# A change to a kernel

A Trainium2 kernel in raw Bass. Each change is traced through the code before it is run; then its result is given, and at the end why.

## The inputs

From the reference program:

~~~python
kernel_name = 'mk_gnn_preln_d4_gnn_r32_11d26d'
~~~

The reference program's inputs, by name, type and shape:

~~~text
x: float32 [3125, 128]
src: int32 [103125]
dst: int32 [103125]
edge_attr_32: float32 [103125, 32]
edge_weight: float32 [103125]
L0_gnn_W1: float32 [128, 288]
L0_gnn_b1: float32 [128]
L0_gnn_W2: float32 [128, 128]
L0_gnn_b2: float32 [128]
L0_gnn_Wu: float32 [128, 128]
L0_gnn_bu: float32 [128]
L0_gnn_gamma: float32 [128]
L0_gnn_beta: float32 [128]
L1_gnn_W1l: float32 [256, 128]
L1_gnn_W1r: float32 [256, 128]
L1_gnn_b1: float32 [256]
L1_gnn_W2l: float32 [48, 256]
L1_gnn_W2r: float32 [48, 256]
L1_gnn_b2: float32 [48]
L1_gnn_W3l: float32 [128, 48]
L1_gnn_W3r: float32 [128, 48]
L1_gnn_b3: float32 [128]
L2_gnn_Wl: float32 [3, 128, 128]
L2_gnn_bl: float32 [3, 128]
L2_gnn_Wr: float32 [3, 128, 128]
L3_gnn_W1: float32 [128, 128]
L3_gnn_b1: float32 [128]
L3_gnn_W2: float32 [128, 128]
L3_gnn_b2: float32 [128]
~~~

## The kernel

This version passes the check below. Parts that the changes do not touch are left out, as marked.

~~~python
import math
from contextlib import ExitStack
import concourse.bass as bass
from concourse import mybir
F32 = mybir.dt.float32
F16 = mybir.dt.float16
BF16 = mybir.dt.bfloat16
F8 = mybir.dt.float8e4
I32 = mybir.dt.int32
ALU = mybir.AluOpType
ACT = mybir.ActivationFunctionType
AX = mybir.AxisListType
# ... lines 13 to 64 left out
GT = 4
G = (NT + GT - 1) // GT
# ... lines 67 to 78 left out
def tiles_of(c):
    return range(FIRST_TILE[c], FIRST_TILE[c + 1])
# ... lines 81 to 91 left out
def group_ap(dram, c):
    t0, t1 = tiles_of(c)[0], tiles_of(c)[-1] + 1
    return dram[t0 * P:t1 * P, :].rearrange("(t p) f -> p t f", p=P)
# ... lines 95 to 112 left out
KEPT = 256
def share_buffers(nc, d):
    top = Carver(d["arena"])
    top.at = H_FIRST - SHARED // 2
    for name, shape, dt in (
# ... lines 118 to 122 left out
            ("per_dst", [P, PAIR, 2, PCOLS], F32)):
# ... lines 124 to 146 left out
    before = [k for k in range(g % SLOTS_P, g + 1, SLOTS_P) if not SLOTS_P <= k < SLOTS_P + AHEAD_P]
# ... lines 148 to 160 left out
def prepare(nc, new, d):
# ... lines 162 to 178 left out
    before = early("before", [P, PARTS_OF_ROW, PWINS], F16)
# ... lines 180 to 198 left out
    b1 = one_strip(d, at + 3, 2 * KEPT + 2048, [P, D], F32)
# ... lines 200 to 211 left out
    hl = sb("pq_parts", [P, 3, GT, 2, 2, D], F16)
# ... lines 213 to 224 left out
    w_c = sb("w_c", [ED, D], F32)
    w_sq = sb("w_sq", [D, 3 * D], F32)
    stats = sb("stats", [P, NT, 6], F32)
    mv = sb("mv", [P, NT, 2], F32)
    std = sb("std", [P, NT], F32)
    rstd = sb("rstd", [P, NT], F32)
    ones_h = sb("ones_h", [P, 1], F16)
    ea_trash = sb("ea_trash", [P, GE], F16)
    per_dst = d["s_per_dst"]
    assert sb.at <= H_FIRST - SHARED // 2
    def in_spans(row):
        return row.rearrange("p (q e) -> p q e", e=SPAN)
    dst_in, edges_in, w_in, blocks_in = new("dst_in"), new("edges_in"), new("wab_in"), new("blocks_in")
    x_in = [new(f"x_in{c}") for c in range(G)]
    pool_step, dve_step = new("pool_step"), new("prep_dve")
    firsts, begun, rows_psum, rows_ready, rows_in = (new("firsts"), new("begun"), new("rows_psum"),
                                                     new("rows_ready"), new("rows_in"))
    start_cols = new("start_cols")
    adj_recs, adj_stored, pair_starts, pair_rows = (new("adj_recs"), new("adj_stored"), new("pair_starts"),
                                                    new("pair_rows"))
    rows_keyed, field_psum, field_act, field_dve = (new("rows_keyed"), new("field_psum"), new("field_act"),
                                                    new("field_dve"))
    ends_psum, part_nos, groups_of = new("ends_psum"), new("part_nos"), new("groups_of")
    rel_ready, src_ready, block_psum = new("rel_ready"), new("src_ready"), new("block_psum")
    per_dst_ready, zeroed, w_squared, w_sums, w_rooted = (new("per_dst_ready"), new("zeroed"), new("w_squared"),
                                                          new("w_sums"), new("w_rooted"))
    varied, stded, normed, h_ready = new("varied"), new("stded"), new("normed"), new("h_ready")
    ht_psum, ht_sb, pq_psum = new("ht_psum"), new("ht_sb"), new("pq_psum")
    p_out, q_out, parts_hi, parts_lo = new("p_out"), new("q_out"), new("parts_hi"), new("parts_lo")
    h_stored, pq_stored, phl_stored = new("h_stored"), *([new(f"{name}_stored{k}") for k in range(3)]
                                                         for name in ("pq", "phl"))
    agg_cleared, w_c_in, w_hi, w_split, src_of_ready, sides = (new("agg_cleared"), new("w_c_in"), new("w_hi"),
                                                               new("w_split"), new("src_of_ready"), new("sides"))
    stored, rel_of_ready = new("prep_stored"), new("rel_of_ready")
    def normalise(dve, step, c):
        t0, t1 = tiles_of(c)[0], tiles_of(c)[-1] + 1
        dve.wait_ge(stded, c + 1)
        step(nc.vector.reciprocal(rstd[:, t0:t1], std[:, t0:t1]))
        for t in tiles_of(c):
            last = nc.vector.tensor_scalar(x[:, t, :], x[:, t, :], mv[:, t, 0:1], rstd[:, t:t + 1],
                                           ALU.subtract, ALU.mult)
        last.then_inc(normed, 1)
    def twice(bank, m):
        return bank.rearrange("p (k e o) -> p k e o", k=4, o=1)[:, :, 0:m, :].broadcast_to([P, 4, m, 2])
    def product_of(c):
        return psum[:, 2 + 2 * (c % 2):4 + 2 * (c % 2), :].rearrange("p b f -> p (b f)")[
            :, 0:len(tiles_of(c)) * 2 * D].rearrange("p (t a f) -> p t a f", a=2, f=D)
    def sync(sp):
        for dst, src in ((dst_i, d["dst"][0:EPAD]), (nxt_i, d["dst"][1:EPAD + 1])):
            sp.dma_start(dst, src.rearrange("(p q e) -> p q e", p=P, e=SPAN)).then_inc(dst_in, 16)
        sp.dma_start(src_i[:, :], d["src"][0:EPAD].rearrange("(p c) -> p c", p=P)).then_inc(edges_in, 16)
        sp.dma_start(w_sb, d["w"][0:EPAD].rearrange("(p q e) -> p q e", p=P, e=SPAN)).then_inc(edges_in, 16)
        for c in range(G):
            t = slice(tiles_of(c)[0], tiles_of(c)[-1] + 1)
            sp.dma_start(x[:, t], group_ap(d["x"], c)).then_inc(x_in[c], 16)
            if c == 1:
                sp.dma_start(w_ab[:, 0:D], d["L0_W1"][0:D, :]).then_inc(w_in, 16)
                sp.dma_start(w_ab[:, D:2 * D], d["L0_W1"][D:2 * D, :]).then_inc(w_in, 16)
                sp.dma_start(w_c[:, :], d["L0_W1"][2 * D:2 * D + ED, :]).then_inc(w_in, 16)
                sp.dma_start(b1[:, :], d["L0_b1"].rearrange("(a f) -> a f", a=1).broadcast_to([P, D])
                             ).then_inc(w_in, 16)
        for k in range(2):
            sp.dma_start(w_c2[k * ED:(k + 1) * ED, :], d["L0_W1"][2 * D:2 * D + ED, :]).then_inc(w_c_in, 16)
        for out, src in ((dst_b, d["dst"][0:EPAD]), (src_b, d["src"])):
            sp.dma_start(out[:, :, :], src.rearrange("(i p e) -> p i e", p=BR, e=P)).then_inc(blocks_in, 16)
        sp.wait_ge(adj_recs, 1)
        sp.dma_start(d["adj_rec"][0:EPAD, :].rearrange("(p c) k -> p c k", p=P), adj_rec[:, :, :]
                     ).then_inc(adj_stored, 16)
        sp.wait_ge(zeroed, 1)
        sp.dma_start(d["adj_rec"][EPAD:EPAD + P, :], zeros[:, 0:2].bitcast(F16)).then_inc(adj_stored, 16)
        sp.dma_start(d["QHL"][0:EDGE, :], zeros[0:EDGE, 0:P].bitcast(F16)).then_inc(stored, 16)
        for c in range(G):
            t = slice(tiles_of(c)[0], tiles_of(c)[-1] + 1)
            n, k = len(tiles_of(c)), c % 3
            if c == 3:
                sp.wait_ge(start_cols, 1)
                for q in range(2):
                    sp.dma_start(ea[:, q], d["ea_quads"][q]).then_inc(ea_in[q], 16)
            if c == 5:
# ... lines 304 to 311 stand in the diff
            sp.dma_start(group_ap(d["Q"], c), pq[:, k, 0:n, 1]).then_inc(pq_stored[k], 16)
            sp.dma_start(group_ap(d["h0"], c), x[:, t]).then_inc(h_stored, 16)
        sp.wait_ge(adj_stored, 32)
        sp.wait_ge(h_stored, 16 * G)
        for k in range(3):
            sp.wait_ge(pq_stored[k], 48 * len(range(k, G, 3)))
        sp.wait_ge(stored, 16 * 2)
    def gpsimd(pool):
        steps = [0]
        def step(ins):
            steps[0] += 1
            ins.then_inc(pool_step, 1)
            pool.wait_ge(pool_step, steps[0])
        nc.gpsimd.iota(first[:, :], [[PAIR, PWINS]], base=0, channel_multiplier=0,
                       allow_small_or_imprecise_dtypes=True).then_inc(firsts, 1)
        nc.gpsimd.memset(ones_h[:, :], 1.0).then_inc(firsts, 1)
        nc.gpsimd.iota(first_col[:, :], [[PAIR * P, PCOLS]], base=0, channel_multiplier=PAIR,
                       allow_small_or_imprecise_dtypes=True).then_inc(firsts, 1)
        nc.gpsimd.memset(zeros[:, :], 0.0).then_inc(zeroed, 1)
        nc.gpsimd.iota(part_i[:, :], [[0, 1]], base=0, channel_multiplier=1,
                       allow_small_or_imprecise_dtypes=True).then_inc(part_nos, 1)
        nc.gpsimd.iota(slot_no[:, :], [[1, P]], base=0, channel_multiplier=0,
                       allow_small_or_imprecise_dtypes=True).then_inc(part_nos, 1)
        nc.gpsimd.tensor_copy(ident_h[:, :], ident[:, :]).then_inc(part_nos, 1)
        nc.gpsimd.iota(group_i[:, 0, :], [[BR, BT]], base=0, channel_multiplier=1,
                       allow_small_or_imprecise_dtypes=True).then_inc(groups_of, 1)
        nc.gpsimd.memset(out_sum[:, :], 0.0).then_inc(groups_of, 1)
        nc.gpsimd.iota(band_no[:, :], [[0, 1]], base=-2 * ED, channel_multiplier=1,
                       allow_small_or_imprecise_dtypes=True).then_inc(agg_cleared, 1)
        nc.gpsimd.iota(iota_band[:, :], [[1, BAND]], base=0, channel_multiplier=0,
                       allow_small_or_imprecise_dtypes=True).then_inc(agg_cleared, 1)
        nc.gpsimd.iota(iota_lo[:, :], [[1, P]], base=0, channel_multiplier=0,
                       allow_small_or_imprecise_dtypes=True).then_inc(agg_cleared, 1)
        nc.gpsimd.iota(iota_key[:, :], [[1, PKEY]], base=0, channel_multiplier=0,
                       allow_small_or_imprecise_dtypes=True).then_inc(agg_cleared, 1)
        nc.gpsimd.memset(minus_most[:, :], -COUNT_MOST).then_inc(agg_cleared, 1)
        nc.gpsimd.memset(d["agg_all"][:, :], 0.0).then_inc(agg_cleared, 1)
        pool.wait_ge(rows_ready, 1)
        for col in range(PCOLS):
            nc.gpsimd.indirect_dma_start(
                dst_rows[:, col, :], None, d["dst"][0:EPAD].rearrange("(r c) -> r c", c=SPAN),
                bass.IndirectOffsetOnAxis(ap=row_i[:, col:col + 1], axis=0)).then_inc(rows_in, 16)
        pool.wait_ge(adj_stored, 32)
        pool.wait_ge(pair_starts, 1)
        for col in range(PCOLS):
            nc.gpsimd.indirect_dma_start(
                rows[:, col].rearrange("p e k -> p (e k)"), None, d["adj_rec"],
                bass.IndirectOffsetOnAxis(ap=start_i[:, col:col + 1], axis=0)).then_inc(pair_rows, 16)
        pool.wait_ge(w_split, 1)
        pool.wait_ge(start_cols, 1)
        nc.gpsimd.tensor_copy(node_side[0:2 * ED, :, :], w_parts[:, :].rearrange(
            "p (a f) -> p a f", a=1).broadcast_to([2 * ED, BANDS_HELD, 2 * D])).then_inc(sides, 1)
        for k in range(3):
            pool.wait_ge(phl_stored[k], 16 * len(range(k, G, 3)))
        pool.wait_ge(src_of_ready, 2)
    def vector(dve):
        steps = [0]
        def step(ins):
            steps[0] += 1
            ins.then_inc(dve_step, 1)
            dve.wait_ge(dve_step, steps[0])
        def search():
            dve.wait_ge(firsts, 3)
            dve.wait_ge(dst_in, 32)
            step(nc.vector.tensor_copy(begins[:, :], dst_i[:, :, 0]))
            for q in range(PARTS_OF_ROW):
                last = nc.vector.tensor_scalar(before[:, q, :], first[:, :], begins[:, q:q + 1], None, ALU.is_gt)
            last.then_inc(begun, 1)
        def edge_fields():
            dve.wait_ge(edges_in, 32)
            nc.vector.tensor_scalar(in_spans(low_i[:, :]), dst_i, WRAP - 1, None, ALU.bitwise_and)
            nc.vector.tensor_scalar(in_spans(adj_rec[:, :, A_W1]), w_sb, UP, None, ALU.mult)
            nc.vector.tensor_scalar(lo_i[:, :], src_i[:, :], P - 1, None, ALU.bitwise_and)
            step(nc.vector.tensor_scalar(hi_i[:, :], src_i[:, :], 7, None, ALU.logical_shift_right))
            dve.wait_ge(rows_psum, 1)
            step(nc.vector.tensor_scalar(row_of[:, :], psum[:, 7, 0:PCOLS], 1.0, 0.0, ALU.subtract, ALU.max))
            nc.vector.tensor_copy(row_i[:, :], row_of[:, :]).then_inc(rows_ready, 1)
        def adj_fields():
            nc.vector.tensor_copy(adj_rec[:, :, A_LO], lo_i[:, :])
# ... lines 391 to 422 left out
        def add_bias(c):
            n, k = len(tiles_of(c)), c % 3
            dve.wait_ge(pq_psum, c + 1)
            if c >= 3:
                dve.wait_ge(pq_stored[k], 48 * (c // 3))
                dve.wait_ge(phl_stored[k], 16 * (c // 3))
            rows_of_b = b1[:, :].rearrange("p (a f) -> p a f", a=1).broadcast_to([P, n, D])
            nc.vector.tensor_tensor(pq[:, k, 0:n, 1], product_of(c)[:, :, 1], rows_of_b, ALU.add
                                    ).then_inc(q_out, 1)
        def low_parts(c):
            n, k = len(tiles_of(c)), c % 3
            dve.wait_ge(parts_hi, c + 1)
            for a in range(2):
                last = nc.vector.scalar_tensor_tensor(
                    out=hl[:, k, 0:n, a, 1], in0=pq[:, k, 0:n, a], scalar=S_MSG, in1=hl[:, k, 0:n, a, 0],
                    op0=ALU.mult, op1=ALU.subtract)
            last.then_inc(parts_lo, 1)
# ... lines 440 to 451 left out
            step(nc.vector.tensor_scalar(part_i[:, :], part_i[:, :], WRAP // PAIR - 1, None, ALU.bitwise_and))
            step(nc.vector.tensor_scalar(base[:, :], part_i[:, :], float(PKEY), None, ALU.mult))
            step(nc.vector.tensor_scalar(past, past, OUTSIDE, base[:, 0:1], ALU.mult, ALU.subtract))
            dve.wait_ge(pair_rows, 16 * PCOLS)
            step(nc.vector.tensor_tensor(rows[:, :, :, A_KEY], rows[:, :, :, A_KEY], past, ALU.add))
            dve.sem_inc(rows_keyed, 1)
        def spread(c):
            dve.wait_ge(x_in[c], 16)
            for t in tiles_of(c):
                last = nc.vector.bn_stats(stats[:, t, :], x[:, t, :])
            step(last)
            for t in tiles_of(c):
                last = nc.vector.bn_aggr(mv[:, t, :], stats[:, t, :])
            last.then_inc(varied, 1)
        def low_weights():
            dve.wait_ge(w_hi, 1)
            nc.vector.scalar_tensor_tensor(out=w_parts[:, D:2 * D], in0=w_c2[:, :], scalar=S_W,
                                           in1=w_parts[:, 0:D], op0=ALU.mult, op1=ALU.subtract
                                           ).then_inc(w_split, 1)
        def ea_low(q):
            dve.wait_ge(hi_done, q + 1)
            nc.vector.scalar_tensor_tensor(out=ea_lo[:, q], in0=ea[:, q], scalar=S_EA, in1=ea_hi[:, q],
                                           op0=ALU.mult, op1=ALU.subtract).then_inc(lo_done, 1)
        search()
        edge_fields()
        spread(0)
        spread(1)
        normalise(dve, step, 0)
        spread(2)
        normalise(dve, step, 1)
        spread(3)
        normalise(dve, step, 2)
        dve.wait_ge(w_in, 64)
        add_bias(0)
        spread(4)
        normalise(dve, step, 3)
        low_parts(0)
        adj_fields()
        add_bias(1)
        spread(5)
        normalise(dve, step, 4)
        low_parts(1)
        starts()
        add_bias(2)
        spread(6)
        normalise(dve, step, 5)
        low_parts(2)
        add_bias(3)
        normalise(dve, step, 6)
        low_parts(3)
        bands()
        add_bias(4)
        low_parts(4)
        add_bias(5)
        low_parts(5)
        low_weights()
        add_bias(6)
        row_lengths()
        low_parts(6)
        dve.wait_ge(block_psum, 1)
        half = BLOCKS // 2
        for i in range(2):
            at = slice(i * half, (i + 1) * half)
            nc.vector.tensor_copy(d["src_of"][:, at], psum[:, i, 0:half]).then_inc(src_of_ready, 1)
        row_fields()
        ea_low(0)
        for n, col in enumerate(range(1, PCOLS, 2)):
            dve.wait_ge(field_psum, col + 1)
            nc.vector.tensor_copy(d["fields"][:, :, col * P:(col + 1) * P, :], twice(psum[:, 4 + col % 4, :], P)
                                  ).then_inc(field_dve, 1)
        ea_low(1)
    def scalar(act):
        def copy_p(c):
            n, k = len(tiles_of(c)), c % 3
            act.wait_ge(q_out, c + 1)
            if c >= 3:
                act.wait_ge(pq_stored[k], 48 * (c // 3))
                act.wait_ge(phl_stored[k], 16 * (c // 3))
            nc.scalar.copy(pq[:, k, 0:n, 0], product_of(c)[:, :, 0]).then_inc(p_out, 1)
        def high_parts(c):
# ... lines 532 to 537 stand in the diff
            nc.scalar.activation(std[:, t0:t0 + n], mv[:, t0:t0 + n, 1], ACT.Sqrt,
                                 bias=d["eps"][:, 0:1]).then_inc(stded, 1)
        def relued(c):
            t0, n = tiles_of(c)[0], len(tiles_of(c))
            act.wait_ge(normed, c + 1)
            nc.scalar.activation(x[:, t0:t0 + n], x[:, t0:t0 + n], ACT.Relu).then_inc(h_ready, 1)
        def copy_ht(c):
            n = len(tiles_of(c))
            act.wait_ge(ht_psum, c + 1)
            if c >= 2:
                act.wait_ge(pq_psum, c - 1)
            nc.scalar.copy(hT[:, c % 2, 0:n * P], psum[:, c % 2, 0:n * P]).then_inc(ht_sb, 1)
        def ea_high(q):
            act.wait_ge(ea_in[q], 16)
            nc.scalar.activation(ea_hi[:, q], ea[:, q], ACT.Copy, scale=S_EA).then_inc(hi_done, 1)
            if q:
                act.wait_ge(squared, q)
            nc.scalar.activation(ea_trash[:, :], ea[:, q], ACT.Square, accum_out=ea_sq[:, q:q + 1]
                                 ).then_inc(squared, 1)
        rooted(0)
        rooted(1)
        relued(0)
        rooted(2)
        relued(1)
        copy_ht(0)
        for c in range(G):
            if c + 3 < G:
                rooted(c + 3)
            if c + 2 < G:
                relued(c + 2)
            if c + 1 < G:
# ... lines 569 to 577 stand in the diff
        ea_high(1)
        act.wait_ge(w_sums, 1)
        nc.scalar.activation(norms[:, 0:3 * D], psum[:, 6, 0:3 * D], ACT.Sqrt).then_inc(w_rooted, 1)
        half = BLOCKS // 2
        act.wait_ge(block_psum, 2)
        for i in range(2):
            at = slice(i * half, (i + 1) * half)
            nc.scalar.copy(d["rel_of"][:, at, :], psum[:, 2 + i, 0:half].rearrange(
                "p (a e) -> p a e", e=1).broadcast_to([P, half, 2])).then_inc(rel_of_ready, 1)
        for col in range(0, PCOLS, 2):
            act.wait_ge(field_psum, col + 1)
            m = min(P, J * PAIRS - col * P)
            nc.scalar.copy(d["fields"][:, :, col * P:col * P + m, :], twice(psum[:, 4 + col % 4, :], m)
                           ).then_inc(field_act, 1)
    def tensor(pe):
        pe.wait_ge(begun, 1)
        for col in range(PCOLS):
            for q in range(PARTS_OF_ROW):
                last = nc.tensor.matmul(psum[:, 7, col:col + 1], before[:, q, col * P:(col + 1) * P],
                                        ones_h[:, 0:1], start=(q == 0), stop=(q == PARTS_OF_ROW - 1))
        last.then_inc(rows_psum, 1)
        pe.wait_ge(w_in, 64)
        def transposes(c):
            pe.wait_ge(h_ready, c + 1)
            if c >= 2:
                pe.wait_ge(ht_sb, c - 1)
            for i, t in enumerate(tiles_of(c)):
                last = nc.tensor.transpose(psum[:, c % 2, i * P:(i + 1) * P], x[:, t, :], ident[:, :])
            last.then_inc(ht_psum, 1)
        transposes(0)
        for c in range(G):
            if c + 1 < G:
                transposes(c + 1)
            pe.wait_ge(ht_sb, c + 1)
            if c >= 2:
                pe.wait_ge(p_out, c - 1)
                pe.wait_ge(q_out, c - 1)
            if c == G - 2:
                pe.wait_ge(start_cols, 1)
                pe.wait_ge(rows_ready, 1)
                nc.tensor.matmul(psum[:, 7, 0:PCOLS], d["next_part"][:, :], start_col[:, 0:PCOLS], start=True,
                                 stop=False)
                nc.tensor.matmul(psum[:, 7, 0:PCOLS], d["first_part"][:, :], start_col[:, 1:PCOLS + 1],
                                 start=False, stop=True).then_inc(ends_psum, 1)
            for i in range(len(tiles_of(c))):
                out = psum[:, 2 + 2 * (c % 2) + i // 2, (i % 2) * 2 * D:(i % 2 + 1) * 2 * D]
                last = nc.tensor.matmul(out, hT[:, c % 2, i * P:(i + 1) * P], w_ab[:, :], start=True, stop=True)
            last.then_inc(pq_psum, 1)
        pe.wait_ge(ht_sb, G)
        pe.wait_ge(src_ready, 1)
        for i in range(BT):
            last = nc.tensor.transpose(psum[:, i // 4, (i % 4) * BR:(i % 4 + 1) * BR], src_f[:, i, :],
                                       ident[0:BR, 0:BR])
        last.then_inc(block_psum, 1)
        pe.wait_ge(p_out, G)
        pe.wait_ge(q_out, G)
        pe.wait_ge(part_nos, 3)
        for i in range(BT):
            last = nc.tensor.matmul(psum[:, 2 + i // 4, (i % 4) * BR:(i % 4 + 1) * BR], rel_b[:, i, :],
                                    ident_h[0:BR, 0:BR], start=True, stop=True)
        last.then_inc(block_psum, 1)
        pe.wait_ge(w_squared, 1)
        nc.tensor.matmul(psum[:, 6, 0:2 * D], ones[:, :], w_sq[:, 0:2 * D], start=True, stop=True)
        nc.tensor.matmul(psum[:, 6, 2 * D:3 * D], ones[0:ED, :], w_sq[0:ED, 2 * D:3 * D], start=True,
                         stop=True).then_inc(w_sums, 1)
        pe.wait_ge(rows_keyed, 1)
        pe.wait_ge(start_cols, 2)
        for col in range(PCOLS):
            if col == 2:
                pe.wait_ge(w_rooted, 1)
            if col >= 4:
                if col % 2:
                    pe.wait_ge(field_dve, (col - 4) // 2 + 1)
                else:
                    pe.wait_ge(field_act, (col - 4) // 2 + 1)
            for k in range(4):
                last = nc.tensor.matmul(psum[:, 4 + col % 4, k * P:(k + 1) * P], rows[:, col, :, k],
                                        ident_h[:, :], start=True, stop=True)
            last.then_inc(field_psum, 1)
    d.update(
        rows=rows, past=past, w_slot=w_slot, w_half=w_half, bad=bad, bad_rows=bad_rows, dst_i=dst_i, nxt_i=nxt_i,
        w_sb=w_sb, rel_b=rel_b, out_of=out_of, length=length, sums=sums, out_sum=out_sum, most=most, norms=norms,
        b1_rows=b1, per_dst=per_dst, per_dst_ready=per_dst_ready, agg_cleared=agg_cleared, sides=sides,
        w_rooted=w_rooted, field_act=field_act, field_dve=field_dve, rel_of_ready=rel_of_ready, h_stored=h_stored, w_in=w_in)
    return sync, gpsimd, vector, scalar, tensor
def edge_pass(nc, new, d, prepared):
    NS, NPRE, NAB = 3, 2, BANDS_HELD
    prepare_sync, prepare_gpsimd, prepare_vector, prepare_scalar, prepare_tensor = prepared
    with ExitStack() as ctx:
        carve = d["carve"]
        carve.at = -(-NT * NCOL // 2 // 32) * 32
        sb = carve
        def own(name, shape, dt):
            return ctx.enter_context(nc.sbuf_tensor(name, shape, dt))
        psum, adj = d["psum"], d["adj"]
        flat_adj = adj.rearrange("p (t n) -> p t n", t=NT)
        fields, agg, src_of, rel_of = d["fields"], d["agg_all"], d["src_of"], d["rel_of"]
        ea, ea_hi, ea_lo, ea_sq = d["s_ea"], d["s_ea_hi"], d["s_ea_lo"], d["s_ea_sq"]
        node_side = d["s_node_side"]
        iota_band, iota_lo, iota_key, band_no = d["s_iota_band"], d["s_iota_lo"], d["s_iota_key"], d["s_band_no"]
        ident_h, minus_most = d["s_ident_h"], d["s_minus_most"]
        ea_in, hi_done, lo_done, squared = d["ea_in"], d["hi_done"], d["lo_done"], d["squared"]
        side = sb("edge_side", [P, NS, QE], F16)
        rel_row = sb("rel_row", [P, 2, QE], F16)
        hot_d = sb("hot_d", [P, 3, MB, BAND], F16)
        msg_hi, msg_lo = sb("msg_hi", [P, 2, GE], F16), sb("msg_lo", [P, 2, GE], F16)
        hot_lo = sb("hot_lo", [P, 2, PAIRS, P], F16)
        hot_key = sb("hot_key", [P, 2, PAIRS, 3, PKEY], F16)
        aw_out = own("aw_out", [P, 3, NKEY], F32)
        trash = sb("edge_trash", [P, GE], F16)
        over = sb("count_over", [P, UNITS * J], F32)
        over_of = sb("over_of", [P, UNIT * PKEY], F16)
        last = sb("flag_parts", [P, 8], F32)
        h0 = sb("tail_h0", [P, 2, D], F32)
        x = own("tail_x", [P, 2, D], F32)
        y, v = own("tail_y", [P, D], F32), own("tail_v", [P, D], F32)
        w2, wu, b2_wide, deg_rows = x[:, 0], x[:, 1], v, y[0:2 * NT, :]
        w2u, b2u, bu = own("w2u", [D, D], F32), own("b2u_rows", [P, D], F32), own("bu_rows", [P, D], F32)
        gamma, beta = own("gamma_rows", [P, D], F32), own("beta_rows", [P, D], F32)
        b2 = sb("b2_col", [D, 1], F32)
        deg_of, wsum, positive = (sb(name, [P, NT], F32) for name in ("deg_of", "tail_wsum", "tail_positive"))
        y_stats, x_stats = sb("y_stats", [P, 6], F32), sb("x_stats", [P, 6], F32)
        y_mv, x_mv = sb("y_mv", [P, 2], F32), sb("x_mv", [P, 2], F32)
        y_std, x_std = sb("y_std", [P, 1], F32), sb("x_std", [P, 1], F32)
        parts = d["h_first"]
        assert carve.at <= H_FIRST - SHARED // 2
        rel_in = [new(f"rel_in{k}") for k in range(2)]
        side_in = [new(f"side_in{k}") for k in range(NS)]
        band_in = [new(f"band_in{k}") for k in range(2)]
        aw_stored = [new(f"aw_stored{k}") for k in range(3)]
        hot_t, hot_ds = new("hot_t"), new("hot_ds")
        equalled, hot_keys = new("equalled"), new("hot_keys")
        pre, relued, cut, summed, added = new("pre"), new("relued"), new("cut"), new("summed"), new("added")
        multiplied, halves_out, weights_out, counted = (new("multiplied"), new("halves_out"), new("weights_out"),
                                                        new("counted"))
        dve_step, flagged, checked, cleared = new("edge_dve"), new("flagged"), new("checked"), new("edge_cleared")
        tail_w_in, deg_in, b2_spread, folded, fold_read = (new("tail_w_in"), new("deg_in"), new("b2_spread"),
                                                           new("folded"), new("fold_read"))
        degrees_read, wsum_ready, wroot = new("degrees_read"), new("wsum_ready"), new("wroot")
        node_in, x_stored = ([new(f"tail_{name}{k}") for k in range(2)] for name in ("node_in", "x_stored"))
        u_psum, u_read, y_varied, y_rooted = new("u_psum"), new("u_read"), new("y_varied"), new("y_rooted")
        x_ready, x_varied, x_rooted, v_given = new("x_ready"), new("x_varied"), new("x_rooted"), new("v_given")
        left_step, deg_psum, deg_rows_out = new("left_step"), new("deg_psum"), new("deg_rows_out")
        deg_t = h0[0:2 * PCOLS].rearrange("p k f -> p (k f)").rearrange("p (e a) -> p e a", a=PAIR)
        v_relued, hi_parts, lo_parts_made = new("v_relued"), new("hi_parts"), new("lo_parts")
        def in_twos(grid):
            return grid.rearrange("p a (e o) -> p a e o", o=2)
        def every_row(row, n):
            return row.rearrange("p (a e o) -> p a e o", a=1, o=2).broadcast_to([P, n, row.shape[1] // 2, 2])
        def every_column(column, width):
            return column.rearrange("p a (e o) -> p a e o", e=1).broadcast_to([P, column.shape[1], width // 2, 2])
        def groups_of_quad(q):
            return min(QUAD, MG - q * QUAD)
        def edges_of_quad(q):
            return slice(q * QE, (q + 1) * QE)
        def pre_of(g):
            return psum[:, g % NPRE, 0:blocks_of(g) * P]
        def pairs_of(j):
            return range(j * UNIT, min((j + 1) * UNIT, PAIRS))
        def bank_of(r, j):
            return psum[:, NPRE + (UNITS * r + j) % RING, 0:len(pairs_of(j)) * 3 * PKEY]
        def third_of(r, j, q):
            n = len(pairs_of(j)) * PKEY
            return bank_of(r, j)[:, q * n:(q + 1) * n].rearrange("p (a t) -> p t a", t=NT)
        def columns_of_unit(grid, j):
            first = PAIR * pairs_of(j)[0]
# ... lines 744 to 767 left out
        with nc.Block() as block:
# ... lines 769 to 862 left out
            def _(pool):
                prepare_gpsimd(pool)
                def gather(g):
# ... lines 866 to 871 left out
                    for k in range(blocks_of(g)):
                        b = g * MB + k
                        nc.gpsimd.indirect_dma_start(
                            slot_of(d, g)[:, k, :], None, d["PHL"],
# ... lines 876 to 879 left out
            def _(dve):
# ... lines 881 to 1028 left out
                per_dst, bad, bad_rows = d["per_dst"], d["bad"], d["bad_rows"]
# ... lines 1030 to 1032 left out
                    ins.then_inc(left_step, 1)
                    dve.wait_ge(left_step, left[0])
                def weights_of_rows():
                    nc.vector.tensor_tensor(w_slot, rows[:, :, :, A_W1], rows[:, :, :, A_W2], ALU.add)
                    linked(nc.vector.tensor_scalar(past, rows[:, :, :, A_KEY], float(NT), None, ALU.is_lt))
                def count_of_first():
                    nc.vector.reduce_sum(sums[:, 0], past, axis=AX.X)
                    linked(nc.vector.tensor_tensor(w_half, w_slot, past, ALU.mult))
                def weight_of_first():
                    linked(nc.vector.reduce_sum(sums[:, 1], w_half, axis=AX.X))
                def weights_of_both():
                    linked(nc.vector.scalar_tensor_tensor(out=w_half, in0=rows[:, :, :, A_KEY], scalar=float(PKEY),
                                                          in1=w_slot, op0=ALU.is_lt, op1=ALU.mult))
                def degrees_of_rows():
                    linked(nc.vector.reduce_sum(sums[:, 2], w_half, axis=AX.X))
                    nc.vector.tensor_scalar(per_dst[:, 0, 0], sums[:, 1], 1 / UP, None, ALU.mult)
                    nc.vector.tensor_copy(per_dst[:, 0, 1], sums[:, 0])
                    nc.vector.tensor_tensor(per_dst[:, 1, 1], d["length"], sums[:, 0], ALU.subtract)
                    linked(nc.vector.tensor_tensor(sums[:, 3], sums[:, 2], sums[:, 1], ALU.subtract))
                    nc.vector.tensor_scalar(per_dst[:, 1, 0], sums[:, 3], 1 / UP, None, ALU.mult
                                            ).then_inc(d["per_dst_ready"], 1)
                def degrees_out():
                    dve.wait_ge(deg_psum, 1)
                    nc.vector.tensor_copy(deg_t.rearrange("p e a -> p a e"), psum[0:2 * PCOLS, 7, 0:PAIR * P].rearrange(
                        "p (a e) -> p a e", a=PAIR)).then_inc(deg_rows_out, 1)
                def out_of_band(k):
                    flat = d["rel_b"].rearrange("p i e -> p (i e)")
                    limit, op = ((0.0, ALU.is_lt), (float(BAND), ALU.is_ge))[k]
                    linked(nc.vector.tensor_scalar(d["out_of"][k], flat, limit, 0.0, op, ALU.add,
                                                   accum_out=out_sum[0:BR, k:k + 1]))
                def most_of_weights():
                    dve.wait_ge(d["w_rooted"], 1)
                    dve.wait_ge(d["w_in"], 64)
                    b1 = d["b1_rows"]
                    for a in range(3):
                        nc.vector.reduce_max(most[:, a:a + 1], norms[:, a * D:(a + 1) * D], axis=AX.X)
                    linked(nc.vector.scalar_tensor_tensor(out=norms[:, 3 * D:4 * D], in0=b1, scalar=-1.0, in1=b1,
                                                          op0=ALU.mult, op1=ALU.max))
                    linked(nc.vector.reduce_max(most[:, 3:4], norms[:, 3 * D:4 * D], axis=AX.X))
                def reach_of_weights():
                    linked(nc.vector.tensor_tensor(most[:, 0:1], most[:, 0:1], most[:, 1:2], ALU.add))
                    linked(nc.vector.scalar_tensor_tensor(out=reach[:, 0:1], in0=most[:, 0:1], scalar=float(D) ** 0.5,
                                                          in1=most[:, 3:4], op0=ALU.mult, op1=ALU.add))
                    linked(nc.vector.tensor_copy(reach[:, 1:2], most[:, 2:3]))
                def bad_order():
                    nc.vector.tensor_tensor(bad[:, :, 0], d["nxt_i"], d["dst_i"], ALU.is_lt)
                def bad_weights(k):
                    op, limit = ((ALU.is_gt, W_MOST), (ALU.is_lt, -W_MOST))[k]
                    linked(nc.vector.tensor_scalar(bad[:, :, 1 + k], d["w_sb"], limit, None, op))
                def sum_bad(q):
                    linked(nc.vector.reduce_sum(bad_rows[:, q:q + 1], bad[:, q].rearrange("p k e -> p (k e)"), axis=AX.X))
                def sum_all_bad():
                    linked(nc.vector.reduce_sum(out_sum[:, 3:4], bad_rows, axis=AX.X))
                    linked(nc.vector.reduce_sum(d["bad_sum"][:, 0:1], out_sum, axis=AX.X))
                def left_over(s):
                    if s == 0:
                        weights_of_rows()
                    if s == 1:
                        count_of_first()
                    if s == 2:
                        weight_of_first()
                    if s == 3:
                        weights_of_both()
                    if s == DEGREES:
                        degrees_of_rows()
                    if s == DEGREES + 1:
                        degrees_out()
                    if s in (10, 11):
                        out_of_band(s - 10)
                    if s == 12:
                        most_of_weights()
                    if s == 13:
                        reach_of_weights()
                    if s == 14:
                        bad_order()
                    if s in (15, 16):
                        bad_weights(s - 15)
                    if 17 <= s < 17 + PARTS_OF_ROW:
                        sum_bad(s - 17)
                    if s == 17 + PARTS_OF_ROW:
                        sum_all_bad()
                dve.wait_ge(d["agg_cleared"], 6)
                dve.wait_ge(d["rel_of_ready"], 2)
                dve.wait_ge(d["field_act"], len(range(0, PCOLS, 2)))
                dve.wait_ge(d["field_dve"], len(range(1, PCOLS, 2)))
                nc.vector.memset(last[:, :], 0.0).then_inc(cleared, 1)
                hold_rows()
                hots(0)
                pair_hots(0)
                for s in range(MG + LAST):
                    if s == FOLD + 1:
                        dve.wait_ge(fold_read, 2)
                    for t in tiles_due(s, 2):
                        dve.wait_ge(u_psum, t + 1)
                    if s + 1 < MG:
                        hots(s + 1)
                    if 1 <= s <= J:
                        whole_weights(s - 1)
                    if s + 1 < J:
                        pair_hots(s + 1)
                    if s < MG:
                        low_parts(s)
                    if 1 <= s <= MG:
                        add(s - 1)
                    if s % QUAD == 2 and s // QUAD + 2 < QUADS:
                        ea_low(s // QUAD + 2)
                    left_over(s)
                    if s == FOLD - 2:
                        spread_b2()
                    if s == FOLD + 1:
                        degrees()
                    if s == FOLD + 3:
                        inverse_roots()
                    if s == CHECK:
                        count_bad()
                    if s == CHECK + 1:
                        most_of_attributes()
                    if s == CHECK + 2:
                        raise_flag()
                    for t in tiles_due(s, 8):
                        low_of_tile(t)
                    for t in tiles_due(s, 6):
                        normalise(t)
                    for t in tiles_due(s, 4):
                        residual(t)
                    for t in tiles_due(s, 2):
                        update(t)
            @block.scalar
            def _(act):
                prepare_scalar(act)
                def ea_high(q):
                    k = q % 2
                    act.wait_ge(ea_in[k], 16 * (q // 2 + 1))
                    if q >= 2:
                        act.wait_ge(side_in[(q - 2) % NS], 16 * 2 * QUAD * ((q - 2) // NS + 1))
                    nc.scalar.activation(ea_hi[:, k], ea[:, k], ACT.Copy, scale=S_EA).then_inc(hi_done, 1)
                    if q:
                        act.wait_ge(squared, q)
                    nc.scalar.activation(trash[:, :], ea[:, k], ACT.Square, accum_out=ea_sq[:, q:q + 1]
                                         ).then_inc(squared, 1)
                def store_weights(r):
                    act.wait_ge(weights_out, UNITS * (r + 1))
                    nc.scalar.dma_start(d["aw"][r], aw_out[:, r % 3, :]).then_inc(aw_stored[r % 3], 16)
                def relu(g):
                    n = blocks_of(g) * P
                    act.wait_ge(pre, g + 1)
                    if g >= 2:
                        act.wait_ge(summed, g - 1)
                    nc.scalar.activation(msg_hi[:, g % 2, 0:n], pre_of(g), ACT.Relu).then_inc(relued, 1)
                def matrix_out(r):
                    if r >= 3:
                        act.wait_ge(aw_stored[r % 3], 16 * (r // 3))
                    for j in range(UNITS):
                        unit = UNITS * r + j
                        act.wait_ge(multiplied, unit + 1)
                        nc.scalar.activation(columns_of_unit(flat_adj[:, :, r * W:(r + 1) * W], j), third_of(r, j, 0),
                                             ACT.Copy, saturate=True)
                        if unit:
                            act.wait_ge(counted, unit)
                        n = len(pairs_of(j))
                        nc.scalar.activation(over_of[:, 0:n * PKEY].rearrange("p (t a) -> p t a", t=NT),
                                             third_of(r, j, 0), ACT.Relu, bias=minus_most[:, 0:1],
                                             accum_out=over[:, unit:unit + 1]).then_inc(counted, 1)
                        nc.scalar.activation(columns_of_unit(
                            aw_out[:, r % 3, :].rearrange("p (t n) -> p t n", t=NT), j), third_of(r, j, 1), ACT.Copy,
                            scale=1 / UP).then_inc(halves_out, 1)
# ... lines 1199 to 1240 left out
            def _(pe):
# ... lines 1242 to 1288 left out
                def turn_degrees():
                    pe.wait_ge(d["per_dst_ready"], 1)
                    for a in range(PAIR):
                        done = nc.tensor.transpose(psum[0:2 * PCOLS, 7, a * P:(a + 1) * P],
                                                   d["per_dst"][:, a].rearrange("p q c -> p (q c)"), d["ident"][:, :])
# ... lines 1294 to 1312 left out
                pe.wait_ge(d["sides"], 1)
# ... lines 1314 to 1613 left out
def crowded_tail(nc, new, d):
# ... lines 1615 to 1665 left out
    def sync(sp):
        def store_x(c):
            sp.wait_ge(x_ready, c + 1)
            sp.dma_start(group_ap(d["x1"], c), x[:, c % SLOTS, 0:len(tiles_of(c))]).then_inc(
# ... lines 1670 to 1684 left out
        for c in range(G + 1):
            if c < G:
# ... lines 1687 to 1690 left out
                sp.dma_start(h0[:, slot, 0:m], group_ap(d["h0"], c)).then_inc(node_in[slot], 16)
                sp.dma_start(x[:, slot, 0:m], group_ap(d["x"], c)).then_inc(node_in[slot], 16)
# ... lines 1693 to 1768 left out
    add_rows, load_nodes, update, root, normalise = crowded_tail(nc, new, d)
# ... lines 1770 to 2088 left out
def late_layers(nc, new, d):
# ... lines 2090 to 2092 left out
    with ExitStack() as ctx:
# ... lines 2094 to 2154 left out
        with nc.Block() as block:
            @block.sync
            def _(sp):
# ... lines 2158 to 2176 left out
                def load_x(source, c, i):
# ... lines 2178 to 2180 left out
                    sp.dma_start(x[:, 0:len(tiles_of(c))], group_ap(source, c)).then_inc(x_in, 16)
                def store_x(target, c, i):
                    sp.wait_ge(x_ready, i + 1)
                    sp.dma_start(group_ap(target, c), x[:, 0:len(tiles_of(c))]).then_inc(x_stored, 16)
# ... lines 2185 to 2208 left out
            def _(pool):
# ... lines 2210 to 2233 left out
                for i, c in enumerate(order[G:]):
# ... lines 2235 to 2237 left out
                    pool.dma_start(x[:, 0:m], group_ap(d["x3"], c)).then_inc(x3_in, 16)
                    pool.wait_ge(x3_ready, i + 1)
                    if c < G - 1:
                        pool.dma_start(group_ap(d["out"], c), x[:, 0:m]).then_inc(out_stored, 16)
# ... lines 2242 to 2741 left out
def kernel(**inputs):
# ... lines 2743 to 2771 left out
    for name, shape in (("records", (EPAD, REC)), ("adj_rec", (EPAD + P, 4)), ("rel", (EPAD,)),
                        ("PHL", (NPAD, 2 * D)), ("QHL", (EDGE + NPAD, 2 * D)), ("dst_row", (EPAD,)), ("h0", (NPAD, D)), ("P", (NPAD, D)),
# ... lines 2774 to 2777 left out
        d[name] = nc.dram_tensor("dram_" + name, shape, F16 if name in ("adj_rec", "rel", "PHL", "QHL") else F32, kind="Internal").ap()
# ... lines 2779 to 2782 left out
~~~

## The check

Each version is built for the chip and then run in the instruction-level simulator with its race detector on. The run must end, and the outputs must be finite and agree with the reference within bounds. A version can fail by a data race, a semaphore race, a deadlock, NaN or inf, wrong values, a read of memory that it has not written, or a refusal by the build. The simulator fills memory that was never written with NaN and refuses most reads of bytes that still belong to an earlier tile.

## Change 1, to the kernel above

~~~diff
--- before.py
+++ after.py
@@ -304,8 +304,6 @@
                 sp.wait_ge(rel_ready, 1)
                 sp.dma_start(d["rel"].rearrange("(i p e) -> p i e", p=BR, e=P), rel_b[:, :, :]).then_inc(stored, 16)
             sp.wait_ge(parts_lo, c + 1)
-            sp.dma_start(group_ap(d["PHL"], c), hl[:, k, 0:n, 0].rearrange("p t q f -> p t (q f)")
-                         ).then_inc(phl_stored[k], 16)
             sp.dma_start(group_ap(d["QHL"][EDGE:EDGE + NPAD, :], c),
                          hl[:, k, 0:n, 1].rearrange("p t q f -> p t (q f)")).then_inc(pq_stored[k], 16)
             sp.dma_start(group_ap(d["P"], c), pq[:, k, 0:n, 0]).then_inc(pq_stored[k], 16)
@@ -532,6 +530,11 @@
             n, k = len(tiles_of(c)), c % 3
             act.wait_ge(p_out, c + 1)
             nc.scalar.activation(hl[:, k, 0:n, :, 0], pq[:, k, 0:n], ACT.Copy, scale=S_MSG).then_inc(parts_hi, 1)
+        def store_p(c):
+            n, k = len(tiles_of(c)), c % 3
+            act.wait_ge(parts_lo, c + 1)
+            nc.scalar.dma_start(group_ap(d["PHL"], c), hl[:, k, 0:n, 0].rearrange("p t q f -> p t (q f)")
+                                ).then_inc(phl_stored[k], 16)
         def rooted(c):
             t0, n = tiles_of(c)[0], len(tiles_of(c))
             act.wait_ge(varied, c + 1)
@@ -569,9 +572,12 @@
                 copy_ht(c + 1)
             copy_p(c)
             high_parts(c)
+            if c:
+                store_p(c - 1)
             if c == 3:
                 act.wait_ge(w_c_in, 32)
                 nc.scalar.activation(w_parts[:, 0:D], w_c2[:, :], ACT.Copy, scale=S_W).then_inc(w_hi, 1)
+        store_p(G - 1)
         nc.scalar.activation(w_sq[:, 0:2 * D], w_ab[:, :], ACT.Square)
         nc.scalar.activation(w_sq[0:ED, 2 * D:3 * D], w_c[:, :], ACT.Square).then_inc(w_squared, 1)
         ea_high(0)
~~~

### Trace

1. Hunk by hunk. Hunk 1 removes from `sync` the store of `hl[:, k, 0:n, 0]` to `d["PHL"]` with `.then_inc(phl_stored[k], 16)`; the QHL, P and Q stores stay. Hunk 2 adds `store_p(c)` in `scalar`: a wait on `parts_lo`, then the same store issued as `nc.scalar.dma_start` with the same increment. Hunk 3 calls `store_p(c - 1)` after `high_parts(c)` for c ≥ 1, and `store_p(G - 1)` after the loop. No buffer, PSUM bank or shape is added.

2. Is the store the same transfer, and legal on its new queue? Source `hl[:, k, 0:n, 0].rearrange("p t q f -> p t (q f)")` and target `group_ap(d["PHL"], c)` are copied unchanged, with `n, k = len(tiles_of(c)), c % 3` computed locally. It is SBUF to DRAM, F16 on both sides, so no cast. The Trainium skill's DMA page makes a DMA issued from ACT an HWDGE one and reserves casts for the software path. Nothing here needs the latter.

3. Counts on `phl_stored`. The vector program names groups 0 to 6, so G = 7. Calls: c = 1..6 give stores 0..5, and the call after the loop gives store 6. Slot 0 receives groups 0, 3, 6 = 48; slot 1 groups 1, 4 = 32; slot 2 groups 2, 5 = 32. Pool waits `16 * len(range(k, G, 3))`, which is 48, 32, 32. `pq_stored[k]` still gets three increments of 16 per group, matching `48 * (c // 3)`.

4. Does the DMA see both halves of its data? Low halves: `low_parts(c)` issues a = 0 then a = 1, and `last.then_inc(parts_lo, 1)` is on the second, on in-order VectorE. High halves come from `high_parts(c)` on ScalarE. Issue on the same queue would not prove that write landed, but `low_parts(c)` begins with `dve.wait_ge(parts_hi, c + 1)`, so `act.wait_ge(parts_lo, c + 1)` covers both writers.

5. Is a slot overwritten while its store is reading? For c = 3, `copy_p(3)` waits `phl_stored[0]` ≥ 16 and `pq_stored[0]` ≥ 48 before ScalarE reaches `high_parts(3)`. VectorE waits on the same values in `add_bias(3)` before `low_parts(3)`. For c = 6 both wait 32 and 96. Store 3 is issued only after `copy_p(3)` has seen store 0 finish, so two stores on one `phl_stored[k]` are never in flight together. Partial completions therefore cannot be mixed.

6. Can ScalarE block on itself? At c = 3 it needs store 0, issued at c = 1. At c = 4 it needs store 1, issued at c = 2; at c = 6, store 3, issued at c = 4. Each request is two iterations earlier on the same queue, so the increment does not sit behind the wait.

7. Does the new `parts_lo` wait form a cycle with VectorE? At c = 1, `copy_p(1)` waits `q_out` ≥ 2, set by `add_bias(1)`, which follows `low_parts(0)`. At c = 3, `add_bias(3)` follows `low_parts(2)`. At c = 4, `low_parts(3)` precedes `bands()` and `add_bias(4)`. At c = 6, `low_parts(5)` precedes `add_bias(6)`. In every trip the earlier `q_out` wait already implies the new one. `w_hi` at c = 3 follows `store_p(2)`, while `low_weights()` comes after `low_parts(5)`; no loop closes.

8. The last call differs: `store_p(6)` waits `parts_lo` ≥ 7 before `w_squared`, `ea_high(0)` and the later square roots. VectorE reaches `low_parts(6)` after `add_bias(6)` and `row_lengths()`. `parts_hi` 7 comes from `high_parts(6)`, already issued. VectorE's `block_psum` and `ea_low(0)` waits come afterwards. PE's `ends_psum` is issued at c = 5, before its wait on `w_squared`. The waits inside `row_lengths()` are left out.

9. Who reads PHL and reuses `hl` afterwards? The PHL gather is on Pool, after its waits of 48, 32, 32, which stay. SP never waited for `phl_stored` in its closing lines, so no explicit SP wait disappears; queue placement was not a completion order before. Whether an edge-pass buffer lies on `pq_parts`, and what orders its first write, rests on layout lines left out.

10. Weighing: no fault appears in the printed lines. The riskiest access is the ScalarE-issued read of `hl` against the rewrite of slot k three groups later, closed by `act.wait_ge(phl_stored[k], 16 * (c // 3))` and its twin in `add_bias`. The residue is reuse of `hl` by the edge pass and `row_lengths()`. The forecast is a pass.

Verdict before the run: it passes the check (chance of passing: 82 in 100).

### Result

The version failed with a data race.

~~~text
RaceCondition: Single-core race (core 0)
WRITE(arena) without proper synchronization with prior op READ(arena) that updates phl_stored0 to 48, but this WRITE only waited on phl_stored0 >= 32. The prior op is SDMA packets on HWDGE queue of Activation (qActDynamicHW) engines 0,1,2,3,4,5,6,7,8,9,10,11,12,13,14,15 (#6 on engine 0).
Prior Instruction I-10124 : ACT DMACopy wait:S[parts_lo]>=7 out=[dt.float16@dram_PHL_set+720896:[[256, 128], [32768, 3], [1, 256]]] in=[dt.float16@arena_set+49440:[[78400, 128], [512, 3], [1, 256]]] queue=qActDynamicHW mode=Copy oob_is_err=True cce_op=AluOpType.bypass single_packet=False ant_dge_precooked=True  update:S[phl_stored0]+=16
Current Instruction I-4341 : DVE TensorTensor out=[dt.float16@arena_set+49440:[[78400, 128], [1, 256]]] in=[dt.float16@psum_set+7936:[[8192, 128], [0, 4], [1, 64]], dt.float16@rel_of_set:[[1632, 128], [2, 4], [0, 32], [1, 2]]] op=AluOpType.is_equal  update:S[hot_ds]++1
~~~

## Trying a fix

The prior op is the ACT store after `parts_lo` ≥ 7, `store_p(6)`: it reads slot 0 of `hl` and takes `phl_stored0` to 48. The current op, a DVE `is_equal` incrementing `hot_ds`, writes `hot_d` over the same arena offset 49440. DVE holds only 32, from `add_bias(6)`. Before the change, PHL preceded QHL, P, Q and `h0` on SP's queue; within a ring their later writes, completion included, follow the PHL read. A wait on such a later store, likely on the exported `h_stored`, therefore covered PHL. `nc.scalar.dma_start` put it on another ring. Slots 1 and 2 have the same gap. DVE must see 48, 32, 32 before its first edge-pass write, the `memset` of `last`; SP needs them before its edge-pass loads. The ends of both preparation programs precede every such write.

~~~diff
--- before.py
+++ after.py
@@ -314,4 +314,5 @@
         for k in range(3):
             sp.wait_ge(pq_stored[k], 48 * len(range(k, G, 3)))
+            sp.wait_ge(phl_stored[k], 16 * len(range(k, G, 3)))
         sp.wait_ge(stored, 16 * 2)
     def gpsimd(pool):
@@ -519,4 +520,6 @@
                                   ).then_inc(field_dve, 1)
         ea_low(1)
+        for k in range(3):
+            dve.wait_ge(phl_stored[k], 16 * len(range(k, G, 3)))
     def scalar(act):
         def copy_p(c):
~~~

With G = 7 the stores total 48, 32 and 32, exactly what DVE and SP now await, so `hots(0)` follows every PHL read. `store_p(6)` needs only `parts_lo` 7, which DVE signals well before the new waits, so no cycle forms. ScalarE's printed edge-pass writes follow DVE or Pool signals. The remaining risk is an earlier reuse of `hl` in left-out lines, which the first message could hide; a pass is much likelier. Chance of passing: 88 in 100.

The patched version passed the check.

The run confirms that the two hunks together close the race; the patched version was not run on a chip. The `dve.wait_ge` lines cure the fault. The `sp.wait_ge` line adds order that the message does not ask for: that "SP needs them before its edge-pass loads" guesses at left-out lines. SP can no longer enter the edge pass before the PHL stores land. The try was stricter than needed where it put the `memset` of `last` as the limit. The message names a later write, and whether `last` lies on `hl` rests on left-out lines. The DVE wait need only come before VectorE's first write over `hl`.

## Why change 1 failed

The deciding rule is read completion within one queue of one engine: the Trainium skill's DMA page says that when a later descriptor there completes, an earlier one has finished reading. Before the change, a wait on some DMA behind PHL on SP's queue must have stood in for a wait on PHL, since the queue is what the change moved. Which DMA VectorE relied on rests on left-out lines. On a chip the write could likewise change bytes that the store has yet to read (not run).

The trace in hindsight. Step 9 went wrong in "queue placement was not a completion order before". For reads on one engine's queue it was one. The step looked for a wait named `phl_stored` and took its absence as nothing lost.

The printed code gave the lead. `carve.at` is set back at the start of `edge_pass`, and both phases assert against `H_FIRST - SHARED // 2`, so reuse of `hl` had to be expected. In the failing version, listing who awaits the full 48 finds Pool alone in the printed lines, in a wait after `sides`. Step 9 did name the reuse as open, and step 10 as residue, yet forecast a pass.

Step 5 is right for slots inside the preparation, but the waits it cites stop at c = 6 and guard nothing after store 6. The counts in steps 3, 5 and 6 hold.

To carry over. When a DMA store moves to another issuing queue, list the waits on later DMAs of the old queue that implied its read was finished. Then check that each later write to the source buffer is still ordered after the last store's read, for example by a wait on its full count, directly or through another engine's signal, or by a wait on a later DMA of the new queue that implies the read is finished.
